# A change to a kernel

A Trainium2 kernel in raw Bass. Each change is traced through the code before it is run; then its result is given, and at the end why.

## The kernel

This version passes the check below. Parts that the changes do not touch are left out, as marked.

~~~python
from contextlib import ExitStack
import numpy as np
import concourse.bass as bass
from concourse import mybir
F32 = mybir.dt.float32
BF16 = mybir.dt.bfloat16
I32 = mybir.dt.int32
ALU = mybir.AluOpType
ACT = mybir.ActivationFunctionType
AX = mybir.AxisListType
ENG = mybir.EngineType
P = 128
GROUP = 16
QUAD = 4
SB = 4 * P
EPS = 1e-5
BANK = 512
LANES = 2
AHEAD = 2
COPIES = QUAD
# ... lines 21 to 29 left out
NREL = 10
NCNT = NREL + 1
PART = 32
COUNT, LOOKUP, PLAIN, FILTER = range(4)
PASSES = [COUNT, LOOKUP, PLAIN, PLAIN, PLAIN, PLAIN, FILTER]
# ... lines 35 to 38 left out
def build(nc, d, out, n_nodes, n_edges):
    nsb = -(-(n_nodes + P) // SB)
    nacc = nsb * SB
    ngroups = -(-n_edges // (GROUP * P))
    ntiles = ngroups * GROUP
# ... lines 44 to 46 left out
    def turns(k, flag):
        return nsb * sum(bool(flag(p)) for p in DENSE[:k])
# ... lines 49 to 58 left out
        return 4 * len(cuts(p))
# ... lines 60 to 66 stand in the diff
        def sb(name, shape, dt=F32):
            return ctx.enter_context(nc.sbuf_tensor(name, shape, dt))
        def sem(name):
            return ctx.enter_context(nc.semaphore(name))
# ... lines 71 to 83 stand in the diff
        first_i = sb("first_i", [P, ntiles], I32)
        rel_dst = sb("rel_dst", [P, ntiles])
        win_i = sb("win_i", [1, ntiles // QUAD], I32)
        etype = sb("etype", [P, ntiles])
        wt_a = sb("wt_a", [P, ntiles])
        wt_deg = sb("wt_deg", [P, ntiles])
        ident = sb("ident", [P, P])
        ident_b = sb("ident_b", [P, P], BF16)
        iota_i = sb("iota_i", [P, P], I32)
        iota = sb("iota", [P, P])
        ones = sb("ones", [P, P])
        iota_b = sb("iota_b", [P, P], BF16)
        sel_deg = sb("sel_deg", [P, P], BF16)
        W = {n: sb(n, [P, w]) for n, w in WEIGHTS}
# ... lines 98 to 107 left out
        zeros = sb("zeros", [P, P])
# ... lines 109 to 114 stand in the diff
        sum_row = sb("sum_row", [P, GROUP], I32)
# ... lines 116 to 122 left out
        yT = sb("yT", [P, SB])
        xn_h = sb("xn_h", [P, 2, 4, P])
# ... lines 125 to 129 left out
        nrm = sb("nrm", [P, 4, 4])
# ... lines 131 to 149 stand in the diff
        inv3 = scratch[:, :].bitcast(BF16)[:, 0:nacc]
        msg = scratch[:, 0:GROUP * P].rearrange("p (u c) -> p u c", u=GROUP)
# ... lines 152 to 168 left out
        ps = [ctx.enter_context(nc.psum_tensor(f"ps{k}", [P, BANK], F32)) for k in range(8)]
# ... lines 170 to 182 left out
        src_staged = sem("src_staged")
# ... lines 184 to 197 stand in the diff
        wide_in = sem("wide_in")
        parts_ready = sem("parts_ready")
        parts_out = sem("parts_out")
        inv_in = sem("inv_in")
# ... lines 202 to 205 left out
        ssp_parts = sem("ssp_parts")
# ... lines 207 to 214 left out
        pick_ready = sem("pick_ready")
# ... lines 216 to 218 left out
        dest_ready = sem("dest_ready")
# ... lines 220 to 225 left out
        y_copy = sem("y_copy")
        out_mm = sem("out_mm")
        out_parts = sem("out_parts")
        y_sum = sem("y_sum")
        y_ready = sem("y_ready")
        upd_mm = sem("upd_mm")
        x_new = sem("x_new")
# ... lines 233 to 240 left out
        hT_mm = sem("hT_mm")
        hT_ready = sem("hT_ready")
        root_mm = sem("root_mm")
        acc_init = sem("acc_init")
# ... lines 245 to 249 left out
        bn_sd = sem("bn_sd")
# ... lines 251 to 257 stand in the diff
        def settle(e):
            e.sem_inc(settled, 1)
        def quads_before(reps, pn):
            return reps * (pn * 4 * ngroups)
        def windows(e, g):
# ... lines 263 to 274 stand in the diff
                if nsb > 2:
# ... lines 276 to 311 left out
        def _(sp):
# ... lines 313 to 315 left out
            for c in range(n_attr):
                n = min(P, ntiles - c * P)
                if c >= 2:
# ... lines 319 to 324 stand in the diff
            sp.wait_ge(counts_out, 16)
# ... lines 326 to 332 left out
            for k, p in enumerate(DENSE):
# ... lines 334 to 365 left out
                            move_x(i)
# ... lines 367 to 372 stand in the diff
                    sp.dma_start(wt_a[:], d["weight"]).then_inc(late_in, 16)
# ... lines 374 to 416 left out
        def _(pool):
# ... lines 418 to 442 left out
            for k, p in enumerate(DENSE):
# ... lines 444 to 462 left out
                if PASSES[k + 1] == FILTER:
                    with pool.Fori(0, reps) as r:
                        with pool.Fori(0, ngroups) as g:
                            n0 = pool.snap((r * ngroups + g) * 4)
                            base = pool.snap(quads_before(reps, 6) + n0)
                            for q in range(4):
                                pool.wait_ge(dest_ready, n0 + (q + 2))
                                pool.wait_ge(add_done, base + (q + 5))
                                for j in range(QUAD):
                                    pool.wait_ge(scattered[j], n0 * 16 + 16 * (q + 1))
                                    pool.sem_inc(sums_free, 1)
                                    pool.indirect_dma_start(
                                        agg_dram[j],
                                        bass.IndirectOffsetOnAxis(ap=sum_row[:, QUAD * q + j:QUAD * q + j + 1], axis=0),
# ... lines 477 to 487 stand in the diff
                                pool.indirect_dma_start(
# ... lines 489 to 500 stand in the diff
                act.activation(b, src, ACT.Relu, bias=bias)
                act.wait_ge(ssp_step, before + 1)
# ... lines 503 to 505 left out
            for k, p in enumerate(DENSE):
# ... lines 507 to 516 left out
                def body(f, l, b=0, uses=0):
# ... lines 518 to 542 left out
                    if f is not None and has_ln(p):
                        n = turns(k, has_ln)
# ... lines 545 to 550 stand in the diff
                                       ).then_inc(acc_init, 1)
# ... lines 552 to 557 left out
                    if l is not None and has_table(p):
                        for c in range(0, nck, 2):
# ... lines 560 to 562 left out
                            act.activation(staged(p, j, *cut), ps[3 + c % 4][:, 0:cut[1] - cut[0]],
# ... lines 564 to 576 stand in the diff
                    def filter_terms(n, b):
# ... lines 578 to 580 left out
                    with act.Fori(0, reps) as r:
                        for q in range(AHEAD):
                            filter_terms(act.snap(r * nq + q), q)
                        with act.Fori(0, ngroups) as g:
                            n0 = act.snap((r * ngroups + g) * 4)
                            base = act.snap(quads_before(reps, 6) + n0)
                            for q in range(4):
                                act.wait_ge(pick_mm, n0 + (q + 3))
                                act.wait_ge(msg_ready, n0 + (q + 3))
# ... lines 590 to 596 stand in the diff
            pe.wait_ge(made, 13)
            pe.wait_ge(loaded, 16 * n_loads)
# ... lines 599 to 604 stand in the diff
            pe.sem_inc(filt_mm, 1)
            pe.sem_inc(aggT_mm, 2)
            for s in (out_mm, tab_mm):
                pe.sem_inc(s, 1)
            reps = reps_of(pe)
            def quad_products(base, q, lhs, m, rhs=hot, summed=True):
                pe.wait_ge(add_done, base + (q + 1))
                pe.wait_ge(hot_ready, base + (q + 1))
                for u in range(QUAD * q, QUAD * (q + 1)):
                    j = u % QUAD
                    o = ps[q][0:m, 0:P] if summed else ps[q][0:m, j * P:(j + 1) * P]
# ... lines 616 to 623 stand in the diff
                    pe.wait_ge(inv_ready, 1)
                    pe.wait_ge(inv_in, 48)
# ... lines 626 to 638 left out
                with pe.Fori(0, reps) as r:
                    if kind == FILTER:
# ... lines 641 to 692 stand in the diff
                                pe.wait_ge(nodes_in[q % 2], quads * 8 + 16 * (q // 2 + 1))
                                pe.wait_ge(pick_ready, quads + (q + 1))
# ... lines 695 to 700 left out
# ... lines 701 to 710 stand in the diff
                hT = hT_s if has_ln(p) else yT
                pe.wait_ge(add_done, quads_before(reps, k + 1) + 4)
# ... lines 713 to 723 left out
                def body(f, l, b=0, uses=0):
                    if p["src"] == "sum":
                        if f is not None:
                            pe.wait_ge(agg_step, f * 3 + 3)
                            pe.wait_ge(y_copy, f + 1)
                            for j in range(4):
                                mm = pe.matmul(ps[1][:, j * P:(j + 1) * P], agg_in[:, b, 0, j, :], ident[:],
                                               start=True, stop=True)
                            mm.then_inc(aggT_mm, 1)
                        if l is not None:
                            pe.wait_ge(y_sum, l + 2)
                            update(l)
                        if f is not None:
                            pe.wait_ge(y_copy, f + 2)
                            pe.wait_ge(out_parts, f + 1)
                            pe.matmul(ps[7][:], W["wout1"][:], flat(h), start=True, stop=True).then_inc(out_mm, 1)
                        return
                    if f is not None and has_upd(p):
                        pe.wait_ge(y_ready, f + (turns(k, has_src) + 1))
                        update(f)
                    if l is None:
                        return
                    if has_ln(p):
                        n = turns(k, has_ln)
                        pe.wait_ge(h_ready, l + (n + 1))
                        pe.wait_ge(hT_ready, l + (n + 1))
                        for j in range(4):
                            mm = pe.matmul(ps[1][:, j * P:(j + 1) * P], h[:, j, :], ident[:], start=True, stop=True)
                        mm.then_inc(hT_mm, 1)
                        pe.wait_ge(hT_ready, l + (n + 2))
                    elif has_table(p):
                        pe.wait_ge(y_ready, l + (turns(k, has_src) + 1))
                    if has_root(p):
                        pe.wait_ge(acc_init, l + (turns(k, has_root) + 1))
                        pe.matmul(ps[2][:], W[p["root"]][:], hT[:], start=True, stop=True).then_inc(root_mm, 1)
                    for c in range(nck):
                        j, cut = c // len(cuts(p)), cuts(p)[c % len(cuts(p))]
                        pe.wait_ge((evac_a, evac_v)[c % 2], l * (nck // 2) + (chunks(k) // 2 + c // 2 + 1))
                        pe.matmul(ps[3 + c % 4][:, 0:cut[1] - cut[0]], hT[:, j * P:(j + 1) * P],
                                  W[p["table"]][:, cut[0]:cut[1]], start=True, stop=True).then_inc(tab_mm, 1)
# ... lines 764 to 771 left out
        def _(dve):
            dve.sem_inc(evac_v, 2)
            steps = [0]
            def step(ins):
                steps[0] += 1
# ... lines 777 to 782 stand in the diff
            step(dve.memset(row_i[:, ntiles:ntiles + GROUP], 0))
# ... lines 784 to 790 left out
            for c in range(n_attr):
# ... lines 792 to 795 left out
                step(dve.tensor_tensor(a, a, best.unsqueeze(2).broadcast_to([P, n, NREL]), ALU.is_equal))
# ... lines 797 to 803 stand in the diff
            step(dve.tensor_reduce(reps_f[:, 1:2], rel_dst[:], AX.X, ALU.min))
# ... lines 805 to 825 left out
            dve.sem_inc(hotT_ready, 2)
            dve.sem_inc(pair_step, 2)
# ... lines 828 to 834 stand in the diff
                dve.tensor_tensor(win0[:, 1:2], win0[:, 0:1], general, ALU.mult).then_inc(win_step, 1)
# ... lines 836 to 848 left out
            def add_quad(base, win, q, target, m):
                dve.wait_ge(mm_done, base + (q + 9))
                dve.wait_ge(add_done, base + (q + 4))
                window = target[:, bass.ds(win[q], P)]
                dve.tensor_tensor(window, ps[q][0:m, 0:P], window, ALU.add).then_inc(add_done, 1)
            def run_pass(pn):
                kind = PASSES[pn]
                finds_dest = pn == len(PASSES) - 2
# ... lines 857 to 863 stand in the diff
                    def stage_rows(g, bank):
                        dve.tensor_copy(row_st[:, bank, :], row_i[:, bass.ds(g * GROUP, GROUP)]).then_inc(row_staged, 1)
# ... lines 866 to 868 left out
                    def one_hots(q, hot_of):
                        for j in range(QUAD):
                            i = hot_of(QUAD * q + j)
                        i.then_inc(hot_ready, 1)
                    def count_group(g):
# ... lines 874 to 884 left out
                        for q in range(4):
                            one_hots(q, lambda u: dve.tensor_scalar(hot_b[:, u, :], iota_b[:], rw_st[:, 0, u:u + 1], None,
                                                                    ALU.is_equal))
# ... lines 888 to 956 stand in the diff
                                for j in range(QUAD):
# ... lines 958 to 963 left out
                                for j in range(QUAD):
                                    u = QUAD * q + j
                                    i = dve.tensor_tensor_reduce(
# ... lines 967 to 973 stand in the diff
                            dve.tensor_scalar(dup[:, 0, :], dup[:, 0, :], 1.0, None, ALU.min).then_inc(dup_step, 1)
                            dve.wait_ge(dup_step, quads + 3)
                            dve.tensor_tensor(dup[:, 2, :], dup[:, 0, :], dup[:, 1, :], ALU.mult).then_inc(dup_step, 1)
                            dve.wait_ge(dup_step, quads + 4)
# ... lines 978 to 1000 stand in the diff
                    dve.tensor_tensor(f_buf[:, 2, b, :], f_buf[:, 0, b, :], f_buf[:, 1, b, :], ALU.add).then_inc(ssp_sum, 1)
# ... lines 1002 to 1020 left out
            def filter_quad(r, g, n, base, q, terms_sum):
# ... lines 1022 to 1026 left out
                                  ).then_inc(hotT_ready, 1)
# ... lines 1028 to 1034 stand in the diff
                                          None, ALU.is_equal)
                i.then_inc(hot_ready, 1)
# ... lines 1037 to 1041 left out
                for u in us:
                    j = u % QUAD
                    i = dve.scalar_tensor_tensor(out=msg[:, u, :], in0=ps[6 + q % 2][:, j * P:(j + 1) * P],
                                                 scalar=rw_st[:, 1, u:u + 1], in1=picked[:, q % 2, j * P:(j + 1) * P],
                                                 op0=ALU.mult, op1=ALU.mult)
                i.then_inc(msg_ready, 1)
                dve.wait_ge(hot_ready, base + (q + 1))
                dve.sem_inc(same_ready, 1)
            run_pass(0)
            dve.wait_ge(add_done, quads_before(reps, 1) + 4)
            dve.wait_ge(counts_out, 16)
            dve.memset(inv3[0:PART, :], 0.0).then_inc(inv_ready, 1)
# ... lines 1054 to 1062 left out
            for k, p in enumerate(DENSE):
# ... lines 1064 to 1136 left out
                elif has_table(p):
                    if has_root(p):
                        dve.wait_ge(acc_init, turns(k + 1, has_root) + 1)
                    else:
# ... lines 1141 to 1149 stand in the diff
    from concourse.bass_utils import run_bass_kernel_spmd
    a = {n: np.asarray(v) for n, v in inputs.items()}
    n_nodes, n_edges = a["x"].shape[0], a["src"].shape[0]
    nacc = -(-(n_nodes + P) // SB) * SB
    ntiles = -(-n_edges // (GROUP * P)) * GROUP
# ... lines 1155 to 1167 left out
        first=np.broadcast_to(np.repeat(dst[0:1, ::QUAD], QUAD, 1), dst.shape),
# ... lines 1169 to 1185 left out
~~~

## The check

Each version is built for the chip and then run in the instruction-level simulator with its race detector on. The run must end, and the outputs must be finite and agree with the reference within bounds. A version can fail by a data race, a semaphore race, a deadlock, NaN or inf, wrong values, a read of memory that it has not written, or a refusal by the build. The simulator fills memory that was never written with NaN and refuses most reads of bytes that still belong to an earlier tile.

## Change 1, to the kernel above

~~~diff
--- before.py
+++ after.py
@@ -60,7 +60,9 @@
     nq = 4 * ngroups + AHEAD
     def chunks(k):
         return nsb * sum(n_chunks(p) for p in DENSE[:k])
+    n_attr = -(-ntiles // P)
     rows_at = 3 * GROUP * P + 6 * BANK
+    type_at = rows_at + GROUP * P
     pairs_of = (ngroups + 1) // 2, ngroups // 2
     apart = 2 if ngroups % 2 == 0 else 1
     with ExitStack() as ctx:
@@ -71,13 +73,14 @@
         x_dram = [d["x"]] + [nc.dram_tensor(f"x{k}_dram", (nacc, P), F32).ap() for k in (1, 2, 3)] + [out]
         x_dram = [x.rearrange("(s j p) c -> p s j c", j=4, p=P) for x in x_dram]
         table_dram = {r: nc.dram_tensor(f"table{r}_dram", (nacc * r, P), F32).ap() for r in (NREL, 3, 1)}
+        type_dram = nc.dram_tensor("type_dram", (ntiles, P), F32).ap()
         agg_dram = [nc.dram_tensor(f"agg{c}_dram", (nacc + P, P), F32).ap() for c in range(COPIES)]
         spread = NCNT * nacc // P
         counts_dram = nc.dram_tensor("counts_dram", (NCNT, nacc), F32).ap()
         parts_dram = [nc.dram_tensor(f"part{k}_dram", (NCNT, nacc), BF16).ap() for k in range(3)]
         over_all = lambda t: t.rearrange("r n -> (r n)").rearrange("(p w) -> p w", p=P)
-        acc = sb("acc", [P, max(nacc, 2 * P * NREL, GROUP * P + 2 * BANK)])
-        scratch = sb("scratch", [P, max(nacc, 3 * GROUP * P + 8 * BANK + 2 * P, 2 * COPIES * SB, rows_at + GROUP * P)])
+        acc = sb("acc", [P, max(nacc, n_attr * P, 2 * P * NREL, GROUP * P + 2 * BANK)])
+        scratch = sb("scratch", [P, max(nacc, 3 * GROUP * P + 8 * BANK + 2 * P, 2 * COPIES * SB, type_at + 2 * BANK)])
         src_i = sb("src_i", [P, ntiles], I32)
         row_i = sb("row_i", [P, ntiles + GROUP], I32)
         dst_i = sb("dst_i", [P, ntiles], I32)
@@ -109,6 +112,7 @@
         lower = sb("lower", [P, P])
         dump = sb("dump", [P, 1])
         place = sb("place", [P, 1])
+        rel_of = sb("rel_of", [P, 4])
         dump_i = sb("dump_i", [P, 1], I32)
         src_st = sb("src_st", [P, GROUP])
         dup = sb("dup", [P, 3, GROUP])
@@ -131,19 +135,21 @@
         flat = lambda t: t[:, :, :].rearrange("p j c -> p (j c)")
         rows = sb("rows", [P, GROUP, P])
         hot = flat(tab_s)[:, 0:GROUP * P].rearrange("p (u n) -> p u n", u=GROUP)
+        hot_banks = {at: [hot, scratch[:, at:at + GROUP * P].rearrange("p (u n) -> p u n", u=GROUP)]
+                     for at in (0, rows_at - GROUP * P)}
         row_banks = [rows, scratch[:, rows_at:rows_at + GROUP * P].rearrange("p (u c) -> p u c", u=GROUP)]
         picked = flat(rows)[:, 0:2 * BANK].rearrange("p (b e) -> p b e", b=2)
         row_st = sb("row_st", [P, 2, GROUP], I32)
         rw_st2 = sb("rw_st", [P, 2, 2, GROUP])
         rw_st = rw_st2[:, 0]
-        wout_st = sb("wout_st", [P, 2, GROUP])
+        wout_st = sb("wout_st", [P, GROUP])
         rel_hot = sb("rel_hot", [P, GROUP, NCNT], BF16)
         rev = sb("rev", [P, NREL])
         junk = xs
         hot_b = flat(tab_s).bitcast(BF16)[:, 0:GROUP * P].rearrange("p (u n) -> p u n", u=GROUP)
-        rel_hot3 = xn_h[:, :, :, :].rearrange("p a j c -> p (a j c)").bitcast(BF16).rearrange(
-            "p (u k) -> p u k", u=GROUP)
-        rel_hotT = yT[:, :].bitcast(BF16).rearrange("p (b e) -> p b e", b=2)
+        rel_hotT = xn_h[:, :, :, :].rearrange("p a j c -> p (a j c)").bitcast(BF16).rearrange("p (q e) -> p q e", q=4)
+        type_row = scratch[:, type_at:type_at + 2 * BANK].rearrange("p (b e) -> p b e", b=2)
+        typeT = acc[:, 0:n_attr * P]
         counts = scratch[0:NCNT, 0:nacc]
         wide = scratch[:, nacc // 2:nacc // 2 + spread]
         wide_part = [scratch[:, nacc // 2 + spread:nacc].bitcast(BF16)[:, k * spread:(k + 1) * spread] for k in range(3)]
@@ -184,14 +190,20 @@
         row_staged = sem("row_staged")
         row_in = [[sem(f"row_in{b}{q}") for q in range(4)] for b in range(2)]
         rw_staged = sem("rw_staged")
-        hot_made = sem("hot_made")
-        deg_step = sem("deg_step")
-        deg_done = sem("deg_done")
         hot_ready = sem("hot_ready")
         mm_done = sem("mm_done")
+        group_mm = sem("group_mm")
+        type_ready = sem("type_ready")
+        typeT_mm = sem("typeT_mm")
+        typeT_ready = sem("typeT_ready")
+        type_out = sem("type_out")
+        type_in = [sem("type_in0"), sem("type_in1")]
+        relT_step = sem("relT_step")
+        deg_mm = sem("deg_mm")
+        deg_used = sem("deg_used")
+        wout_used = sem("wout_used")
         add_done = sem("add_done")
         rel_ready = sem("rel_ready")
-        relT_mm = sem("relT_mm")
         relT_ready = sem("relT_ready")
         look_mm = sem("look_mm")
         counts_out = sem("counts_out")
@@ -251,7 +263,6 @@
         bn_ready = sem("bn_ready")
         settled = sem("settled")
         n_loads = 3 + len(WEIGHTS) + 2 + len(ROWS)
-        n_attr = -(-ntiles // P)
         def reps_of(e):
             e.wait_ge(reps_ready, 1)
             return e.value_load(reps_i[0:1, 0:1], min_val=1, max_val=nwin)
@@ -263,12 +274,17 @@
             return nc.values_load_multi_w_load_instructions(
                 win_i[0:1, bass.ds(g * QUAD, QUAD)], engines=[e.engine], min_val=0, max_val=n_nodes,
                 skip_runtime_bounds_check_because="a destination or the start of a window of nodes, from 0 to n_nodes")[1]
-        def groups_by_bank(e, body):
-            with e.Fori(0, ngroups // 2) as i:
-                body(i * 2, 0, i)
-                body(i * 2 + 1, 1, i)
-            if ngroups % 2:
-                body(ngroups - 1, 0, ngroups // 2)
+        def hots(pn):
+            return hot_banks[0 if pn == 5 else rows_at - GROUP * P]
+        def walk(e, body):
+            body(0, 0, 0, True, ngroups == 1)
+            middle = max(ngroups - 2, 0) // 2
+            if middle:
+                with e.Fori(0, middle) as i:
+                    body(i * 2 + 1, 1, i, False, False)
+                    body(i * 2 + 2, 0, i + 1, False, False)
+            for g in range(1 + 2 * middle, ngroups):
+                body(g, g % 2, g // 2, False, g == ngroups - 1)
         def superblocks(e, p, body):
             if p["src"] == "sum":
                 body(0, None, 0, 0)
@@ -319,6 +335,10 @@
                     sp.wait_ge(attr_used, c - 1)
                 sp.dma_start(attr[:, c % 2, 0:n, :], d["attr"][:, c * P:c * P + n, :]).then_inc(attr_in[c % 2], 16)
             reps = reps_of(sp)
+            for c in range(n_attr):
+                n = min(P, ntiles - c * P)
+                sp.wait_ge(typeT_ready, c + 1)
+                sp.dma_start(type_dram[c * P:c * P + n, :], typeT[0:n, c * P:(c + 1) * P]).then_inc(type_out, 16)
             sp.wait_ge(add_done, quads_before(reps, 1) + 4)
             settle(sp)
             sp.dma_start(counts_dram, counts).then_inc(counts_out, 16)
@@ -367,6 +387,16 @@
                 if k == 0:
                     sp.wait_ge(tab_mm, chunks(1) + 1)
                     sp.dma_start(W["wrel"][:], d["wrel2"]).then_inc(wrel2_in, 16)
+                    sp.wait_ge(inv_in, 48)
+                    sp.wait_ge(type_out, 16 * n_attr)
+                    with sp.Fori(0, reps) as r:
+                        with sp.Fori(0, ngroups) as g:
+                            for q in range(4):
+                                sp.wait_ge(relT_ready, (r * ngroups + g) * 4 + (q + 1))
+                                settle(sp)
+                                sp.dma_start(type_row[:, q % 2, :], type_dram[bass.ds(g * GROUP + q * QUAD, QUAD), :]
+                                             .rearrange("t e -> (t e)").unsqueeze(0).broadcast_to([P, BANK])
+                                             ).then_inc(type_in[q % 2], 16)
                 if k == 1:
                     sp.wait_ge(add_done, quads_before(reps, 3) + 4)
                     sp.dma_start(etype[:, :].bitcast(I32), d["type"]).then_inc(late_in, 16)
@@ -477,11 +507,10 @@
                                         sums[:, q, j * P:(j + 1) * P], None, compute_op=ALU.add).then_inc(scattered[j], 16)
                     continue
                 with pool.Fori(0, reps) as r:
-                    def gather(g, bank, i):
-                        turn = pool.snap(reps * (k * ngroups) + r * ngroups + g)
-                        used = pool.snap(reps * (4 * ngroups) + turn * 4)
+                    def gather(g, bank, i, first, last):
+                        turn = pool.snap((reps * k + r) * ngroups + g)
                         pool.wait_ge(row_staged, (reps * k + r) * (ngroups + 1) + g + 1)
-                        pool.wait_ge(mm_done, used + 4 * (3 - apart))
+                        pool.wait_ge(group_mm, turn + (3 - apart))
                         settle(pool)
                         for q in range(4):
                             for u in range(QUAD * q, QUAD * (q + 1)):
@@ -489,12 +518,18 @@
                                     row_banks[bank][:, u, :], None, table_dram[p["rels"]],
                                     bass.IndirectOffsetOnAxis(ap=row_st[:, bank, u:u + 1], axis=0)
                                 ).then_inc(row_in[bank][q], 16)
-                    groups_by_bank(pool, gather)
+                    walk(pool, gather)
         @block.scalar
         def _(act):
             act.sem_inc(evac_a, 2)
-            for s in (relT_ready, y_copy, out_parts, pick_ready, ssp_parts, hT_ready, acc_init):
+            act.sem_inc(relT_ready, 2)
+            for s in (y_copy, out_parts, pick_ready, ssp_parts, hT_ready, acc_init):
                 act.sem_inc(s, 1)
+            for c in range(n_attr):
+                n = min(P, ntiles - c * P)
+                act.wait_ge(typeT_mm, c + 1)
+                act.activation(typeT[0:n, c * P:(c + 1) * P], ps[c // QUAD % 4][0:n, c % QUAD * P:(c % QUAD + 1) * P],
+                               ACT.Copy).then_inc(typeT_ready, 1)
             reps = reps_of(act)
             def softplus_terms(src, bias, a, b, sig, before):
                 act.activation(a, src, ACT.Abs, bias=bias).then_inc(ssp_step, 1)
@@ -545,6 +580,8 @@
                         act.wait_ge(var_ready, f + (n + 1))
                         act.activation(nrm[:, :, 1], nrm[:, :, 0], ACT.Sqrt).then_inc(sd_ready, 1)
                     if l is not None and has_root(p):
+                        if k == 0:
+                            act.wait_ge(type_out, 16 * n_attr)
                         act.wait_ge(root_mm, l + (turns(k, has_root) + 1))
                         settle(act)
                         act.activation(acc[:, bass.ds(l * SB, SB)], ps[2][:], ACT.Identity, bias=col[p["bias"]]
@@ -564,13 +601,20 @@
                                            ACT.Copy).then_inc(evac_a, 1)
                 superblocks(act, p, body)
                 if k + 1 < len(PASSES) and PASSES[k + 1] == LOOKUP:
+                    act.wait_ge(hT_mm, turns(k + 1, has_ln))
+                    settle(act)
                     with act.Fori(0, reps) as r:
                         with act.Fori(0, ngroups) as g:
+                            turn = act.snap(r * ngroups + g)
+                            n = act.snap(turn * 4)
                             for q in range(4):
-                                n = (r * ngroups + g) * 4 + q
-                                act.wait_ge(look_mm, n + 1)
-                                act.wait_ge(relT_mm, n + 1)
-                                act.activation(rel_hotT[:, q % 2, :], ps[4][:], ACT.Copy).then_inc(relT_ready, 1)
+                                act.wait_ge(type_in[q % 2], turn * 32 + 16 * (q // 2 + 1))
+                                act.wait_ge(relT_ready, n + (q + 2))
+                                act.activation(yT[:], type_row[:, q % 2, :], ACT.Abs, bias=rel_of[:, 3:4]).then_inc(relT_step, 1)
+                                act.wait_ge(look_mm, turn * 2 + (q // 2 + 1))
+                                act.wait_ge(relT_step, n + (q + 1))
+                                act.activation(rel_hotT[:, q, :], yT[:], ACT.Relu, bias=ones[:, 0:1], scale=-1.0
+                                               ).then_inc(relT_ready, 1)
                 if k == 5:
                     settle(act)
                     nc.scalar.preload_act_table_set("natural_log_exp_and_others")
@@ -590,7 +634,7 @@
                                 act.activation(picked[:, q % 2, :], ps[5][:], ACT.Copy).then_inc(pick_ready, 1)
                                 filter_terms(act.snap(r * nq + g * 4 + (q + AHEAD)), q % 2)
                                 act.wait_ge(sums_free, n0 * 4 + 4 * (q + 1))
-                                act.wait_ge(mm_done, base + (q + 9))
+                                act.wait_ge(mm_done, quads_before(reps, 1) + n0 + (q + 9))
                                 act.activation(sums[:, q, :], ps[q][:], ACT.Copy).then_inc(add_done, 1)
         @block.tensor
         def _(pe):
@@ -599,6 +643,7 @@
             pe.wait_ge(bad_ready, 1)
             pe.matmul(ps[7][:, 0:1], ones[:], reps_f[:, 3:4], start=True, stop=True).then_inc(bad_sum, 1)
             pe.sem_inc(mm_done, 8)
+            pe.sem_inc(group_mm, 2)
             pe.sem_inc(f1_mm, 4)
             pe.sem_inc(look_mm, 2)
             pe.sem_inc(pick_mm, 2)
@@ -616,8 +661,40 @@
                     mm = pe.matmul(o, lhs[:, u, :], rhs[:, u, :], start=j == 0 or not summed,
                                    stop=j == QUAD - 1 or not summed)
                 mm.then_inc(mm_done, 1)
-            def gathered(landed, bank, q):
-                pe.wait_ge(row_in[bank][q], landed + 64)
+            def gathered_products(pn, r, g, bank, i):
+                base = pe.snap(quads_before(reps, pn) + (r * ngroups + g) * 4)
+                landed = pe.snap(((reps * (pn - 1) + r) * pairs_of[bank] + i) * 64)
+                rows, hot = row_banks[bank], hots(pn)[bank]
+                pe.wait_ge(add_done, base)
+                for q in range(4):
+                    pe.wait_ge(hot_ready, base + (q + 1))
+                    pe.wait_ge(row_in[bank][q], landed + 64)
+                    for u in range(QUAD * q, QUAD * (q + 1)):
+                        mm = pe.matmul(ps[bank][:, q * P:(q + 1) * P], rows[:, u, :], hot[:, u, :],
+                                       start=u % QUAD == 0, stop=u % QUAD == QUAD - 1)
+                mm.then_inc(group_mm, 1)
+            def look_up(pn, r, g):
+                turn = r * ngroups + g
+                base = pe.snap(quads_before(reps, pn) + turn * 4)
+                quads = pe.snap(turn * 4)
+                win = windows(pe, g)
+                for q in range(4):
+                    window = inv3[:, bass.ds(win[q], P)]
+                    pe.wait_ge(relT_ready, quads + (q + 3))
+                    pe.wait_ge(hot_ready, base + (q - 3) if q > 2 else base - (3 - q))
+                    for j in range(QUAD):
+                        mm = pe.matmul(ps[2 + q][:, j * P:(j + 1) * P], rel_hotT[:, q, j * P:(j + 1) * P], window,
+                                       start=True, stop=True)
+                    if q % 2:
+                        mm.then_inc(look_mm, 1)
+            def look_up_degrees(pn, r, g, bank):
+                base = pe.snap(quads_before(reps, pn) + (r * ngroups + g) * 4)
+                win = windows(pe, g)
+                pe.wait_ge(hot_ready, base - 4)
+                for q in range(4):
+                    mm = pe.matmul(ps[2 + bank][:, q * P:(q + 1) * P], sel_deg[:], inv3[:, bass.ds(win[q], P)],
+                                   start=True, stop=True)
+                mm.then_inc(deg_mm, 1)
             def run_pass(pn):
                 kind = PASSES[pn]
                 if kind == LOOKUP:
@@ -641,52 +718,28 @@
                         for q in range(AHEAD):
                             first_product(r, q)
                         filter_product(r, 0, 0)
-                    if kind == LOOKUP:
+                    if kind == LOOKUP or pn == 2:
                         pe.wait_ge(win_ready, reps * pn + r + 1)
                         settle(pe)
-                    def group(g, bank=0, i=0):
-                        rows = row_banks[bank]
+                    def gather_group(g, bank, i, first, last):
+                        if kind == LOOKUP:
+                            if first:
+                                look_up(pn, r, g)
+                            if not last:
+                                look_up(pn, r, g + 1)
+                        if pn == 2:
+                            if first:
+                                look_up_degrees(pn, r, g, bank)
+                            if not last:
+                                look_up_degrees(pn, r, g + 1, 1 - bank)
+                        gathered_products(pn, r, g, bank, i)
+                    def group(g):
                         base = pe.snap(quads_before(reps, pn) + (r * ngroups + g) * 4)
                         quads = pe.snap((r * ngroups + g) * 4)
-                        if kind in (LOOKUP, PLAIN):
-                            landed = pe.snap(((reps * (pn - 1) + r) * pairs_of[bank] + i) * 64)
                         if kind == COUNT:
                             pe.wait_ge(rel_ready, r * ngroups + g + 1)
                             for q in range(4):
                                 quad_products(base, q, rel_hot, NCNT, hot_b)
-                        if kind == PLAIN:
-                            for q in range(4):
-                                gathered(landed, bank, q)
-                                quad_products(base, q, rows, P)
-                        if kind == LOOKUP:
-                            pe.wait_ge(rel_ready, reps * ngroups + (r * ngroups + g) * 3 + 3)
-                            def transpose_relations(q):
-                                pe.wait_ge(relT_ready, quads + (q + 1))
-                                for j in range(QUAD):
-                                    mm = pe.matmul(ps[4][:, j * P:(j + 1) * P], rel_hot3[:, QUAD * q + j, :],
-                                                   ident_b[:], start=True, stop=True)
-                                mm.then_inc(relT_mm, 1)
-                            def look_up(q):
-                                window = inv3[:, bass.ds(win[q], P)]
-                                pe.wait_ge(relT_ready, quads + (q + 2))
-                                pe.wait_ge(hot_ready, base + (q - 1) if q else base)
-                                pe.wait_ge(deg_done, quads + (q + 1))
-                                pe.matmul(ps[7][:, 0:P], sel_deg[:], window, start=True, stop=True)
-                                for j in range(QUAD):
-                                    mm = pe.matmul(ps[5 + q % 2][:, j * P:(j + 1) * P],
-                                                   rel_hotT[:, q % 2, j * P:(j + 1) * P], window, start=True, stop=True)
-                                mm.then_inc(look_mm, 1)
-                            win = windows(pe, g)
-                            transpose_relations(0)
-                            look_up(0)
-                            transpose_relations(1)
-                            for q in range(4):
-                                if q + 1 < 4:
-                                    look_up(q + 1)
-                                if q + 2 < 4:
-                                    transpose_relations(q + 2)
-                                gathered(landed, bank, q)
-                                quad_products(base, q, rows, P)
                         if kind == FILTER:
                             for q in range(4):
                                 pe.wait_ge(hotT_ready, quads + (q + 3))
@@ -701,10 +754,18 @@
                                 pe.wait_ge(msg_ready, quads + (q + 5))
                                 quad_products(base, q, same, P, msg, summed=False)
                     if kind in (LOOKUP, PLAIN):
-                        groups_by_bank(pe, group)
+                        walk(pe, gather_group)
                     else:
                         with pe.Fori(0, ngroups) as g:
                             group(g)
+            pe.wait_ge(type_ready, 1)
+            for c in range(n_attr):
+                n = min(P, ntiles - c * P)
+                if c // QUAD >= 4 and c % QUAD == 0:
+                    pe.wait_ge(typeT_ready, c - 12)
+                pe.matmul(ps[c // QUAD % 4][0:n, c % QUAD * P:(c % QUAD + 1) * P], etype[:, c * P:c * P + n], ident[:],
+                          start=True, stop=True).then_inc(typeT_mm, 1)
+            pe.wait_ge(typeT_ready, n_attr)
             run_pass(0)
             for k, p in enumerate(DENSE):
                 nck = n_chunks(p)
@@ -777,6 +838,8 @@
                 ins.then_inc(prep, 1)
                 dve.wait_ge(prep, steps[0])
             step(dve.memset(scratch[:, 0:nacc], 0.0))
+            dve.sem_inc(wout_used, 1)
+            dve.sem_inc(deg_used, 1)
             step(dve.memset(rel_hot[:], 1.0))
             step(dve.memset(wt_a[:], 0.0))
             step(dve.memset(wt_deg[:], 0.0))
@@ -797,7 +860,13 @@
                 step(dve.tensor_tensor(a, a, rev[:].unsqueeze(1).broadcast_to([P, n, NREL]), ALU.mult))
                 dve.tensor_reduce(best, a, AX.X, ALU.max).then_inc(attr_used, 1)
             dve.wait_ge(attr_used, n_attr)
-            step(dve.tensor_scalar(etype[:], etype[:], -1.0, float(NREL), ALU.mult, ALU.add))
+            dve.tensor_scalar(etype[:], etype[:], -1.0, float(NREL), ALU.mult, ALU.add).then_inc(type_ready, 1)
+            dve.wait_ge(type_ready, 1)
+            for k in range(3):
+                step(dve.tensor_scalar(rel_of[:, k:k + 1], place[:], (k + 1) * PART - 0.5, float(PART), ALU.is_gt, ALU.mult))
+            step(dve.tensor_scalar(rel_of[:, 3:4], place[:], -1.0, None, ALU.mult))
+            for k in range(3):
+                step(dve.tensor_tensor(rel_of[:, 3:4], rel_of[:, 3:4], rel_of[:, k:k + 1], ALU.add))
             dve.wait_ge(loaded, 16 * n_loads)
             step(dve.tensor_tensor(rel_dst[:], dst_i[:], first_i[:], ALU.subtract))
             step(dve.tensor_reduce(reps_f[:, 0:1], rel_dst[:], AX.X, ALU.max))
@@ -828,7 +897,7 @@
             dve.sem_inc(dup_step, 1)
             dve.sem_inc(msg_ready, 4)
             dve.sem_inc(same_ready, 4)
-            for s in (deg_done, x_new, y_sum, dest_ready):
+            for s in (x_new, y_sum, dest_ready):
                 dve.sem_inc(s, 1)
             def set_windows(pn, r):
                 n = dve.snap((reps * pn + r) * 3)
@@ -857,7 +926,7 @@
                 if finds_dest:
                     dve.wait_ge(x_out, 16 * turns(pn, has_xout))
                     dve.wait_ge(hT_mm, turns(pn, has_ln))
-                weights = {2: wt_a, 3: wt_a, 4: wt_deg, 5: wt_deg}.get(pn)
+                weights = {1: wt_a, 2: wt_a, 3: wt_a, 4: wt_deg, 5: wt_deg}.get(pn)
                 step(dve.memset(win0[:, 0:1], 0.0))
                 with dve.Fori(0, reps) as r:
                     set_windows(pn, r)
@@ -888,69 +957,56 @@
                             if q >= 1:
                                 add_quad(base, win, q - 1, counts, NCNT)
                         add_quad(base, win, 3, counts, NCNT)
-                    def weigh(q, w, looked_up, out, accum_sem):
-                        for j in range(QUAD):
-                            u = QUAD * q + j
-                            i = dve.tensor_tensor_reduce(
-                                out=out(u), in0=looked_up(j), in1=hot[:, u, :], scale=1.0, scalar=0.0,
-                                op0=ALU.mult, op1=ALU.add, accum_out=wout_st[:, w, u:u + 1])
-                        i.then_inc(accum_sem, 1)
-                    def lookup_group(g, bank, i):
+                    def add_group(g, done, bank):
+                        base = dve.snap((reps * pn + r) * (4 * ngroups) + g * 4)
+                        win = windows(dve, g)
+                        dve.wait_ge(group_mm, done)
+                        for q in range(4):
+                            window = acc[:, bass.ds(win[q], P)]
+                            dve.wait_ge(add_done, base + (q + 4))
+                            dve.tensor_tensor(window, ps[bank][:, q * P:(q + 1) * P], window, ALU.add).then_inc(add_done, 1)
+                    def gather_group(g, bank, i, first, last):
                         turn = dve.snap((reps * pn + r) * ngroups + g)
                         base = dve.snap(turn * 4)
-                        quads = dve.snap((r * ngroups + g) * 4)
-                        win = windows(dve, g)
-                        dve.wait_ge(mm_done, base + 8)
-                        stage_rows(g + 1, 1 - bank)
-                        dve.tensor_copy(rw_st[:, 0, :], rel_dst[:, bass.ds(g * GROUP, GROUP)]).then_inc(rw_staged, 1)
-                        dve.tensor_copy(rw_st[:, 1, :], etype[:, bass.ds(g * GROUP, GROUP)]).then_inc(rw_staged, 1)
-                        dve.wait_ge(rw_staged, turn * 2 + 2)
-                        for k in (1, 2, 3):
-                            dve.tensor_tensor(rel_hot3[:, :, k * PART:k * PART + NREL],
-                                              rw_st[:, 1, :].unsqueeze(2).broadcast_to([P, GROUP, NREL]),
-                                              iota[:, 0:NREL].unsqueeze(1).broadcast_to([P, GROUP, NREL]), ALU.is_equal
-                                              ).then_inc(rel_ready, 1)
-                        for u in range(GROUP):
-                            i = dve.tensor_scalar(hot[:, u, :], iota[:], rw_st[:, 0, u:u + 1], None, ALU.is_equal)
-                        i.then_inc(hot_made, 1)
-                        dve.wait_ge(hot_made, r * ngroups + g + 1)
-                        for q in range(4):
-                            dve.wait_ge(look_mm, quads + (q + 3))
-                            weigh(q, 1, lambda j: ps[7][:, 0:P], lambda u: junk[:, u % QUAD, :], deg_step)
-                            if q >= 2:
-                                add_quad(base, win, q - 2, acc, P)
-                            dve.wait_ge(deg_step, quads + (q + 1))
-                            dve.sem_inc(deg_done, 1)
-                            weigh(q, 0, lambda j: ps[5 + q % 2][:, j * P:(j + 1) * P], lambda u: hot[:, u, :], hot_ready)
-                        add_quad(base, win, 2, acc, P)
-                        add_quad(base, win, 3, acc, P)
-                        dve.wait_ge(hot_ready, base + 4)
-                        for full, w in ((wt_a, 0), (wt_deg, 1)):
+                        gathers = dve.snap((reps * (pn - 1) + r) * ngroups + g)
+                        here = dve.snap(r * ngroups + g)
+                        quads = dve.snap(here * 4)
+                        rw, hot = rw_st2[:, bank], hots(pn)[bank]
+                        def weigh(q, looked_up, out, sig):
+                            for j in range(QUAD):
+                                u = QUAD * q + j
+                                i = dve.scalar_tensor_tensor(out=out(u), in0=iota[:], scalar=rw[:, 0, u:u + 1],
+                                                             in1=looked_up(j), op0=ALU.is_equal, op1=ALU.mult,
+                                                             accum_out=wout_st[:, u:u + 1])
+                            i.then_inc(sig, 1)
+                        def keep_weights(full, sig, n):
+                            dve.wait_ge(sig, n)
                             part = full[:, bass.ds(g * GROUP, GROUP)]
-                            dve.tensor_tensor(part, wout_st[:, w, :], part, ALU.add)
-                    def plain_group(g, bank, first, last):
-                        turn = dve.snap((reps * pn + r) * ngroups + g)
-                        base = dve.snap(turn * 4)
-                        rw = rw_st2[:, bank]
-                        before = None if first else dve.snap(base - 4)
-                        quads = dve.snap((r * ngroups + g) * 4)
-                        if not first:
-                            win = windows(dve, g - 1)
+                            dve.tensor_tensor(part, wout_st[:], part, ALU.add).then_inc(wout_used, 1)
                         dve.tensor_copy(rw[:, 0, :], rel_dst[:, bass.ds(g * GROUP, GROUP)]).then_inc(rw_staged, 1)
                         dve.tensor_copy(rw[:, 1, :], weights[:, bass.ds(g * GROUP, GROUP)]).then_inc(rw_staged, 1)
                         if finds_dest:
                             dve.wait_ge(dup_step, quads + 1)
                             settle(dve)
                             dve.tensor_copy(src_st[:], src_i[:, bass.ds(g * GROUP, GROUP)]).then_inc(src_staged, 1)
-                            dve.wait_ge(src_staged, r * ngroups + g + 1)
+                            dve.wait_ge(src_staged, here + 1)
                         dve.wait_ge(rw_staged, turn * 2 + 2)
+                        if kind == LOOKUP:
+                            dve.wait_ge(wout_used, here + 1)
+                        if pn == 2:
+                            dve.wait_ge(wout_used, reps * ngroups + here + 1)
+                            dve.wait_ge(deg_mm, here + 1)
+                            settle(dve)
+                            for q in range(4):
+                                dve.wait_ge(deg_used, quads + (q + 1))
+                                weigh(q, lambda j: ps[2 + bank][:, q * P:(q + 1) * P], lambda u: junk[:, u % QUAD, :], deg_used)
                         for q in range(4):
-                            if first:
-                                dve.wait_ge(mm_done, base + (q + 5))
+                            if kind == LOOKUP:
+                                dve.wait_ge(look_mm, here * 2 + (q // 2 + 3))
+                                weigh(q, lambda j: ps[2 + q][:, j * P:(j + 1) * P], lambda u: hot[:, u, :], hot_ready)
                             else:
-                                add_quad(before, win, q, acc, P)
-                            one_hots(q, lambda u: dve.tensor_scalar(hot[:, u, :], iota[:], rw[:, 0, u:u + 1],
-                                                                    rw[:, 1, u:u + 1], ALU.is_equal, ALU.mult))
+                                one_hots(q, lambda u: dve.tensor_scalar(hot[:, u, :], iota[:], rw[:, 0, u:u + 1],
+                                                                        rw[:, 1, u:u + 1], ALU.is_equal, ALU.mult))
                             if finds_dest:
                                 dve.wait_ge(src_in[q], quads * 4 + 16)
                                 dve.wait_ge(pair_step, (quads + q) * 2 + 2)
@@ -967,7 +1023,13 @@
                                         out=pairs_junk[:, j, :], in0=pairs[:, j, :], in1=lower[:], scale=1.0,
                                         scalar=0.0, op0=ALU.mult, op1=ALU.add, accum_out=dup[:, 0, u:u + 1])
                                 i.then_inc(pair_step, 1)
+                        if not first:
+                            add_group(g - 1, gathers + 2, 1 - bank)
                         stage_rows(g + 1, 1 - bank)
+                        if kind == LOOKUP:
+                            keep_weights(wt_a, hot_ready, base + 4)
+                        if pn == 2:
+                            keep_weights(wt_deg, deg_used, quads + 5)
                         if finds_dest:
                             dve.tensor_scalar(dup[:, 1, :], src_st[:], -1.0, dump[:], ALU.mult, ALU.add).then_inc(dup_step, 1)
                             dve.wait_ge(pair_step, quads * 2 + 10)
@@ -978,23 +1040,12 @@
                             dve.tensor_tensor(dest[:, bass.ds(g * GROUP, GROUP)], src_st[:], dup[:, 2, :], ALU.add
                                               ).then_inc(dup_step, 1)
                         if last:
-                            win = windows(dve, g)
-                            for q in range(4):
-                                add_quad(base, win, q, acc, P)
+                            add_group(g, gathers + 3, bank)
                     if kind == COUNT:
                         with dve.Fori(0, ngroups) as g:
                             count_group(g)
-                    elif kind == LOOKUP:
-                        groups_by_bank(dve, lookup_group)
                     else:
-                        plain_group(0, 0, True, ngroups == 1)
-                        middle = (ngroups - 2) // 2 if ngroups > 2 else 0
-                        if middle:
-                            with dve.Fori(0, middle) as i:
-                                plain_group(i * 2 + 1, 1, False, False)
-                                plain_group(i * 2 + 2, 0, False, False)
-                        for g in range(1 + 2 * middle, ngroups):
-                            plain_group(g, g % 2, False, g == ngroups - 1)
+                        walk(dve, gather_group)
             def filter_pass():
                 def terms_sum(n, b):
                     dve.wait_ge(ssp_parts, n + 2)
@@ -1028,7 +1079,7 @@
                 dve.wait_ge(filt_mm, r * (4 * ngroups + 1) + g * 4 + (q + 1))
                 terms_sum(r * nq + g * 4 + (q + 1), (q + 1) % 2)
                 dve.wait_ge(src_in[q], reps * (16 * ngroups) + n * 4 + (16 - 4 * q))
-                dve.wait_ge(mm_done, base + (q + 5))
+                dve.wait_ge(mm_done, quads_before(reps, 1) + n + 5)
                 for u in us:
                     j = u % QUAD
                     i = dve.tensor_scalar(same[:, u, :], src_row[:, q, j * P:(j + 1) * P], rw_st[:, 0, u:u + 1],
@@ -1141,9 +1192,6 @@
                         dve.wait_ge(y_ready, turns(k + 1, has_src))
                         dve.memset(acc[:], 0.0)
                     wait_stores(dve, k)
-                    if PASSES[k + 1] == LOOKUP:
-                        dve.wait_ge(hT_mm, turns(k + 1, has_ln))
-                        step(dve.memset(xn_h[:], 0.0))
                     run_pass(k + 1)
 def kernel(**inputs):
     import concourse.bacc as bacc
~~~

### Trace

1. Hunks in order.
 - `n_attr` moves up; `type_at = rows_at + GROUP*P`; new DRAM tensor `type_dram`; `acc` and `scratch` may grow.
 - New `rel_of`, `hot_banks`; `wout_st` loses one dimension; `rel_hotT` moves to `xn_h`; new `type_row` (scratch) and `typeT` (acc).
 - Semaphores: `group_mm`, `type_*`, `typeT_*`, `relT_step`, `deg_mm`, `deg_used`, `wout_used` are added; `hot_made`, `deg_step`, `deg_done`, `relT_mm` go.
 - `groups_by_bank` becomes `walk`.
 - SP stores `typeT`, and later broadcasts `type_dram` into `type_row`.
 - Pool gathers wait on `group_mm`.
 - ACT evacuates the type transposes from ps[0..3] and builds `rel_hotT`.
 - PE gets `gathered_products` (ps[0], ps[1]), `look_up` (ps[2..5]), `look_up_degrees` (ps[2], ps[3]) and the type transposes.
 - DVE gets one `gather_group` for passes 1 to 5; the degree weights move to pass 2; the filter's `mm_done` bases change.

2. `walk` counts. ngroups=1 gives body(0,0,0,True,True). ngroups=4 gives middle=1, so groups 0, 1, 2 and tail 3 with i=0,0,1,1. ngroups=5 gives middle=1, then tails 3 and 4 with banks 1,0 and i=1,2. These fit `pairs_of`. Each gathered quad adds 4*16=64 to `row_in[bank][q]`, as `landed + 64` expects.

3. Gather reuse. `group_mm` starts at 2. For even ngroups, gather turn 2 waits for 3, which is turn 0 finished. For odd ngroups the wait is turn+2, so two adjacent bank-0 groups over a repetition edge are ordered. Row bank 1 looks free at turn 1, but `row_staged` comes from DVE after the first look-ups, hence after `inv_in`.

4. Product banks. `gathered_products` waits `add_done >= base`. With four initial credits, as `add_quad`'s base+(q+4) implies, that means group g-2 is added, which is right for alternating banks. At an odd repetition edge both groups use ps[0]; `hot_ready, base+1` is produced by DVE only after the previous `add_group`, so it closes. Four sequential accumulation groups share one bank. By the Trainium skill's PSUM page a first matmul clears bits, not data, so the completed quads keep their sums. DVE waits gathers+2 for g-1 and gathers+3 for the last; for gather 0, `group_mm` is 3 when complete. Correct.

5. Hot buffers. Group g writes bank g%2. The body of g-1 called `add_group(g-2)`, so PE has read the old hot. With `rows_at`=9216, bank 1 is scratch columns 7168..9215. `inv3` uses fp32 columns below nacc/2, so overlap would need nacc above 14336; that size is not printed.

6. Lookup operands. SP quad N waits `relT_ready >= N+1`; with two credits that is quad N-2 read. ACT then waits for `type_in[q%2]` at turn*32+16 or +32. The `yT` rewrite waits N+2, meaning quad N-1's Relu ended. For turn 1, q=2, `look_mm >= 4` means both pairs of turn 0 ended (2+2). PE waits quads+q+3, matching the new Relu output. Any earlier PE reads of `yT` would be covered, because SP first waits `tab_mm, chunks(1)+1`.

7. Values. If `place` is the partition number, `rel_of[:,3]` becomes -(p mod 32), and Relu(1-Abs(type-p mod 32)) is one-hot for integer types. Partitions 0..31 now have hot rows too, but `inv3[0:PART]` is set to 0.0, so they add zero. The writer of `place` lies in left-out lines; its order against the earlier read cannot be settled.

8. Lookup banks. For g+1, q=0 waits base(g+1)-3, so quad 0 of g was weighed; q=3 waits base(g+1). DVE waits `look_mm` 3,3,4,4 for group 0. PE's two leading look-ups need only group 0's weighing, which needs only look-up 0. No cycle.

9. Weights and degrees. `wout_used` starts at 1 and rises once per group, so here+1 protects `wout_st`; pass 2 adds reps*ngroups. `deg_used` begins at 1; quad values 1,2,3,4 and `keep_weights` at 5 agree. PE signals `deg_mm` after all four matmuls of the bank, so DVE does not read beside that write. Group g+1's degree bank was last read in g-1, before the hots that `base-4` counts. `scalar_tensor_tensor` has one PSUM input and [P,1] scalars, within the VectorE rules; for its accumulator output in this builder the Trainium skill does not say.

10. `junk` is `xs`, now written in pass 2. Could a store from dense 1 still read it? SP loads later than pass 2 follow `add_done, quads_before(reps,3)+4`, but the source of the x store and `wait_stores` are left out. This stays open.

11. Filter bases. `mm_done` now counts only COUNT and FILTER. ACT's quads_before(reps,1)+n0+(q+9) fits 8 credits. In `filter_quad`, the `src_in` count 4n+16-4q shows that n contains q, so n+5 equals the old distance.

12. Type transposes. PE runs, for every c,
`pe.matmul(ps[c // QUAD % 4][0:n, c % QUAD * P:...], ...).then_inc(typeT_mm, 1)`.
ACT runs `act.wait_ge(typeT_mm, c + 1)` and reads the same 128-column slice. For c=0, PE writes ps[0] columns 0..127 and raises the count to 1, and ACT starts reading. For c=1, PE writes ps[0] columns 128..255. Is there a wait between? PE's only wait in the loop is under `c // QUAD >= 4 and c % QUAD == 0`, first true at c=16. At c=1 the condition is false, so nothing makes PE wait for ACT. The bytes differ, but the bank and quadrants are the same.

13. The Trainium skill's PSUM page says a TensorE write and a ScalarE read of one bank and quadrant at the same time raise a collision even at disjoint columns. The need is n_attr >= 2, that is more than 128 tiles. The kept `if c >= 2` and the new handling of c >= 16 point to such sizes, though the size is not printed. The wait at c=16 (`typeT_ready` 4) protects reuse of old bytes only. The final `typeT_ready, n_attr` comes after the conflict.

14. `typeT` over the attribute buffers in `acc` is ordered by `attr_used` through `type_ready`. The later overwrite waits `type_out, 16 * n_attr`. Both close.

15. Weighing. The group pipeline's counts close. The earliest fault is PE writing the next type chunk into ps[0] while ACT evacuates the previous one, a bank conflict before pass 0. It depends on more than one chunk and on the checker applying the bank rule. The `xs` junk and `place` remain weaker possibilities. The forecast is a data race, held with moderate confidence.

Verdict before the run: it fails with a data race (chance of passing: 46 in 100).

### Result

The version failed with a data race.

~~~text
PsumBankConflict: PSUM bank conflict (core 0): Activation READ(ps0) and the earlier PE WRITE(ps0) both use PSUM bank 0, partitions 0-31, and nothing orders them: the earlier instruction is PE instruction #5 and engine Activation is only synchronized with PE instructions through #2.
Prior Instruction I-3144 :  PE Matmult out=[dt.float32@ps0_set+384:[[512, 128], [1, 128]]] in=[dt.float32@ident_set:[[128, 128], [1, 128]], dt.float32@etype_set+384:[[1664, 128], [1, 128]]] start_tensor_calc=True stop_tensor_calc=True tile_size=(128, 128) tile_position=(0, 0)  update:S[typeT_mm]++1
Current Instruction I-2269 : ACT Activation wait:S[typeT_mm]>=1 out=[dt.float32@acc_set:[[12800, 128], [1, 128]]] in=[dt.float32@ps0_set:[[512, 128], [1, 128]], 0, 1, 0] func=ActivationFunctionType.Copy  update:S[typeT_ready]++1
~~~

## Why change 1 failed

Another version passed the same check. Against the failing version (the hunks that bear on the fault; 7 others are left out):

~~~diff
--- before.py
+++ after.py
@@ -528,8 +528,7 @@
             for c in range(n_attr):
                 n = min(P, ntiles - c * P)
                 act.wait_ge(typeT_mm, c + 1)
-                act.activation(typeT[0:n, c * P:(c + 1) * P], ps[c // QUAD % 4][0:n, c % QUAD * P:(c % QUAD + 1) * P],
-                               ACT.Copy).then_inc(typeT_ready, 1)
+                act.activation(typeT[0:n, c * P:(c + 1) * P], ps[c % 4][0:n, 0:P], ACT.Copy).then_inc(typeT_ready, 1)
             reps = reps_of(act)
             def softplus_terms(src, bias, a, b, sig, before):
                 act.activation(a, src, ACT.Abs, bias=bias).then_inc(ssp_step, 1)
@@ -761,9 +760,9 @@
             pe.wait_ge(type_ready, 1)
             for c in range(n_attr):
                 n = min(P, ntiles - c * P)
-                if c // QUAD >= 4 and c % QUAD == 0:
-                    pe.wait_ge(typeT_ready, c - 12)
-                pe.matmul(ps[c // QUAD % 4][0:n, c % QUAD * P:(c % QUAD + 1) * P], etype[:, c * P:c * P + n], ident[:],
+                if c >= 4:
+                    pe.wait_ge(typeT_ready, c - 3)
+                pe.matmul(ps[c % 4][0:n, 0:P], etype[:, c * P:c * P + n], ident[:],
                           start=True, stop=True).then_inc(typeT_mm, 1)
             pe.wait_ge(typeT_ready, n_attr)
             run_pass(0)
~~~

The message names the type transposes placed before `run_pass(0)`. For chunks 0 to 3, `ps[c // QUAD % 4]` is ps0 each time, at columns `c % QUAD * P`. ACT reads chunk 0 after `typeT_mm` reaches 1. PE may already be writing chunk 3, at `ps0_set+384` from `etype_set+384`.

PE instruction #1 is the `bad_sum` matmul and #2 is chunk 0, so #5 is chunk 3. ACT's wait covers #2 only. The `etype` row of 1664 columns gives 13 chunks, so `if c // QUAD >= 4 and c % QUAD == 0`, first true at c = 16, never issues a wait. Nothing orders the pair in either direction.

The repair puts chunk c in `ps[c % 4][0:n, 0:P]` on both engines and adds `pe.wait_ge(typeT_ready, c - 3)` from c = 4. Before each write, ACT has therefore evacuated chunk c-4, the last user of that bank. This is a cure.

The deciding rule is in the message and in the Trainium skill's PSUM page: different engines must be kept apart by bank and quadrant, even at disjoint columns. By that page, a TensorE write meeting a ScalarE read ends in status 1004 and mostly wrong read data. A chip would be harmed where the two overlap in time; not run.

The trace in hindsight. The forecast was right. Steps 12 and 13 decided it, naming the missing PE wait and the disjoint-column rule. Step 5 places hot bank 1 at scratch columns 7168..9215 for every pass, while `hots(5)` puts it at columns 0..2047. Step 13 inferred more than one chunk; the message settles it with 1664 columns, so 13 chunks. Its `acc` row of 12800 also closes the doubt in step 5: `nacc` is the only printed term of that maximum able to give 12800, which is below 14336. Step 12 illustrates with chunk 1, while the message catches chunk 3; the mechanism is the same. Steps 7 and 10 rested on left-out lines. The printed hunks of the passing version do not touch the `place` and `junk` lines they doubted, but 7 hunks are left out, so those doubts stay open here.

To carry over. When a change packs several TensorE outputs into one PSUM bank and another engine evacuates them one by one, check that every later write to that bank and quadrant waits for the reads already allowed. Evaluate any guarded wait at the real trip count to see whether it is issued at all.
